# A change to a kernel

A Trainium2 kernel in raw Bass. Each change is traced through the code before it is run; then its result is given, and at the end why.

## The inputs

From the reference program:

~~~python
kernel_name = 'mk_audio_tower_d1_tok_audfeat256_r4_4c1b69'
~~~

The reference program's inputs, by name, type and shape:

~~~text
x: float32 [8, 4, 375]
L0_tok_W1: float32 [64, 4]
L0_tok_b1: float32 [64]
L0_tok_W2: float32 [64, 64]
L0_tok_b2: float32 [64]
L0_tok_W3: float32 [64, 4]
L0_tok_b3: float32 [64]
L0_tok_W4: float32 [64, 64]
L0_tok_b4: float32 [64]
L0_attn_edge_index: int32 [2, 16384]
L0_attn_edge_attr: float32 [16384, 3]
L0_attn_Wq: float32 [64, 64]
L0_attn_bq: float32 [64]
L0_attn_Wk: float32 [64, 64]
L0_attn_bk: float32 [64]
L0_attn_Wv: float32 [64, 64]
L0_attn_bv: float32 [64]
L0_attn_Wo: float32 [64, 64]
L0_attn_bo: float32 [64]
L0_attn_We: float32 [3, 8]
L0_attn_be: float32 [8]
L0_ffn_W_gat: float32 [64, 16]
L0_ffn_att_src: float32 [4, 4]
L0_ffn_att_dst: float32 [4, 4]
L0_ffn_b_gat: float32 [16]
L0_ffn_ln_gamma: float32 [16]
L0_ffn_ln_beta: float32 [16]
L0_ffn_W1: float32 [4, 64, 128]
L0_ffn_b1: float32 [4, 128]
L0_ffn_W2: float32 [4, 128, 64]
L0_ffn_b2: float32 [4, 64]
L0_ffn_edge_index: int32 [2, 262144]
~~~

## The kernel

This version passes the check below. Parts that the changes do not touch are left out, as marked.

~~~python
from contextlib import ExitStack
import numpy as np
import concourse.bass as bass
from concourse import mybir
F32 = mybir.dt.float32
F16 = mybir.dt.float16
BF16 = mybir.dt.bfloat16
I32 = mybir.dt.int32
ALU = mybir.AluOpType
ACT = mybir.ActivationFunctionType
AX = mybir.AxisListType.X
MAX_ALL = bass.bass_isa.ReduceOp.max
B, DIN, L, D = 8, 4, 375, 64
STEPS = 8
H, HD = 8, 8
M = B * L
P = 125
KT = L // P
NT = M // P
GH, EX = 4, 4
GF = GH * EX
HID = 2 * D
E_ATT = 16384
JA = E_ATT // 128
E_GAT = 262144
JG = E_GAT // 128
LAST = M - 1
EPS = 1e-5
NEG = -1e30
MAGIC = 12582912.0
CAP = 104
OWN_PARTS, OWN_KEEP = 4, 40
RANKS = 8
SLOTS = 128 * RANKS
SRC_BITS, TILE_BITS = 12, 5
SKIP = float(P * SLOTS + 72000)
SPLIT, LONG = 80, 96
GROUP = 64
PART, KEEP = 128, 48
NPART = JG // PART
KEPT = NPART * KEEP
HOTS = KEPT // 16
ATTR_AT = 8
FEW = 72
NO_SLOT = float(L * 128)
RES = 2 * GH + GF
Q_PART = (0, 0, 1, 0, 2, 1)
K_PART = (0, 1, 0, 2, 0, 1)
BIAS_ROW = 8 * len(Q_PART)
MAX_ROW = BIAS_ROW + 3
MAX_PARTS = 2
ONES_ROW = 3 * H
def constants():
# ... lines 54 to 63 left out
        for part in range(3):
# ... lines 65 to 71 left out
    fold = np.ascontiguousarray(np.tile(np.eye(32, dtype=np.float32), (4, 1))[:, :NT])
# ... lines 73 to 84 left out
def graph_transformer_block(nc, x, w_step, w_in, w_mix, w_c,
# ... lines 86 to 90 left out
    with ctx:
        def sb(name, shape, dt=F32):
            return ctx.enter_context(nc.sbuf_tensor(name, shape, dt))
        def sem(name):
            return ctx.enter_context(nc.semaphore(name))
        exchange = nc.dram_tensor("exchange", (P * SLOTS, 1), F32, kind="Internal").ap()
        node_rows = nc.dram_tensor("node_rows", (M, GF + GH), F32, kind="Internal").ap()
        beyond_few = nc.dram_tensor("beyond_few", (128, 1), F32, kind="Internal").ap()
        last_edges = nc.dram_tensor("last_edges", (L * 128, 1), F32, kind="Internal").ap()
        edge_rows = nc.dram_tensor("edge_rows", (P * CAP, RES), F32, kind="Internal").ap()
        ps = ctx.enter_context(nc.psum_tensor("ps", [128, 8, 512], F32))
        wstep = sb("wstep", [128, 128])
        win = sb("win", [6, 128])
        wmix = sb("wmix", [128, D])
        wc = sb("wc", [7, D])
# ... lines 106 to 124 left out
        part = sb("part", [128, 1])
# ... lines 126 to 130 left out
        big = sb("big", [128, 8, JG])
        def view(first, at, shape, dt=F32):
            n = int(np.prod(shape))
            flat = big[:, first:8, :].rearrange("p a b -> p (a b)")
            flat = flat[:, at:at + n] if dt is F32 else flat[:, at:at + n // 2].bitcast(dt)
            names = "abcd"[:len(shape)]
            if len(shape) == 1:
                return flat
            return flat.rearrange(f"p ({' '.join(names)}) -> p {' '.join(names)}", **dict(zip(names[1:], shape[1:])))
        h = sb("h", [128, NT, D])
        xn = sb("xn", [128, NT, D])
        sq = sb("sq", [128, NT, D])
# ... lines 143 to 193 left out
        member = sb("member", [128, CAP, NT])
        at_least = tok_x[:, :, :].rearrange("p a b -> p (a b)")[:, 0:NT * CAP].rearrange("p (t c) -> p t c", t=NT)
        spare = member[:, :, :].rearrange("p a b -> p (a b)")
        tgt_key, tgt_list, tgt_val, tgt_slot, tgt_new = (spare[:, k * JA:(k + 1) * JA] for k in range(5))
        tgt_no, tgt_j, tgt_slot_i = (spare[:, k * JA:(k + 1) * JA].bitcast(I32) for k in range(5, 8))
        endf = sb("endf", [128, 2, NT])
        end_idx = sb("end_idx", [128, NT], I32)
        has_real = sb("has_real", [128, NT])
        flags = sb("flags", [128, 5])
        clamped = sb("clamped", [128, NT])
        clampT = sb("clampT", [128, 128])
        got = state[:, :, :].rearrange("p a b -> p (a b)")[:, 0:CAP * (GF + GH)].rearrange(
            "p (c f) -> p c f", f=GF + GH)
# ... lines 207 to 216 left out
        ends = sb("ends", [128, NT, RES])
# ... lines 218 to 226 left out
        gnum = sb("gnum", [128, NT, GF])
        gsq = sb("gsq", [128, NT, GF])
        own_row = sb("own_row", [128, 1])
        gate = sb("gate", [128, NT, EX])
        hid = tok_x[:, 0:EX, :]
        yexp = view(0, 0, [NT, EX, D])
        wide = view(3, 0, [CAP * NT])
        res = view(5, 0, [CAP, RES])
# ... lines 235 to 243 left out
        vec = sem("vec")
# ... lines 245 to 270 left out
        centred = sem("centred")
        squared = sem("squared")
# ... lines 273 to 276 left out
        xn_ready = sem("xn_ready")
# ... lines 278 to 306 left out
        lists_ready = sem("lists_ready")
        hid_full = sem("hid_full")
        hid_ready = sem("hid_ready")
        y_full = sem("y_full")
        y_copied = sem("y_copied")
        exp_in = sem("exp_in")
        exp_out = sem("exp_out")
        res_ready = sem("res_ready")
        res_out = sem("res_out")
        ends_in = sem("ends_in")
        out_ready = sem("out_ready")
        out_done = sem("out_done")
        flags_ready = sem("flags_ready")
        flags_done = sem("flags_done")
        over_own = sem("over_own")
        over_ready = sem("over_ready")
# ... lines 323 to 327 left out
        g_ends_gathered = sem("g_ends_gathered")
# ... lines 329 to 338 left out
        class Own:
            def __init__(self, eng, own):
                self.eng, self.own, self.n = eng, own, 0
            def did(self, ins):
                ins.then_inc(self.own, 1)
                self.n += 1
            def settle(self):
                self.eng.wait_ge(self.own, self.n)
        def take(eng, s, n):
            eng.wait_ge(s, n)
            eng.sem_clear(s)
        def if_lists_overflowed(eng, body):
            eng.wait_ge(over_ready, 1)
            over = eng.value_load(over_i[0:1, 0:1], min_val=0, max_val=1)
            with eng.If(over > 0):
                with eng.Fori(0, E_GAT // GROUP) as i:
                    body(i)
        EARLY = 6
        N_CONSTS = 7
        N_WEIGHTS = 10
        HALF_U = ((0, 2), (64, 0))
        FIRST = [("qk", 0, 0), ("q0", 0, 0), ("k0", 0, 0), ("q1", 0, 0), ("k1", 0, 0), ("score", 0, 0), ("q2", 0, 0),
                 ("score", 1, 0), ("k2", 0, 0), ("score", 2, 0), ("q3", 0, 0), ("score", 3, 0), ("k3", 0, 0),
                 ("score", 4, 0), ("qk", 0, 1), ("score", 5, 0), ("v", 0, 0), ("score", 6, 0),
                 ("score", 7, 0), ("q0", 0, 1), ("k0", 0, 1), ("max0", 0, 0), ("q1", 0, 1), ("k1", 0, 1),
                 ("q2", 0, 1), ("k2", 0, 1), ("q3", 0, 1), ("k3", 0, 1)]
        ASIDE = [[("qk", 2), ("max1", 0)], [("norm1", -1), ("q0", 2)], [("k0", 2), ("onT", -1)], [("q1", 2), ("v", 1)],
                 [("k1", 2), ("out", -1)], [("q2", 2), ("norm0", 0)], [("k2", 2), ("max0", 1)], [("q3", 2), ("k3", 2)]]
        NOT_SHARED = ("score", "exp", "pv", "hist", "owner6", "owner7")
# ... lines 368 to 388 left out
        def shared(seq):
            return sum(kind not in NOT_SHARED for kind, _, _ in seq)
        N_FIRST, N_ZERO, N_TURN = shared(FIRST), shared(order(2, "hist", 0)), shared(order(2, "hist"))
        N_SIX = N_FIRST + N_ZERO + (B - 3) * N_TURN
        N_SEVEN = N_SIX + shared(order(1, "owner6"))
        N_SHARED = N_SEVEN + shared(order(0, "owner7"))
        def first_free_of(n):
            return (misc_free if n % 2 else first_free), n // 2 + 1
        def turns(eng, body):
            body(0, 0, N_FIRST, 2, "hist", 0)
            with eng.Fori(0, B // 2 - 2) as i:
                for par in (1, 0):
                    b = 2 * i + (2 - par)
                    body(b, par, (b - 1) * N_TURN + (N_FIRST + N_ZERO), 2, "hist")
            body(B - 3, 1, N_SIX - N_TURN, 2, "hist")
            body(B - 2, 0, N_SIX, 1, "owner6")
            body(B - 1, 1, N_SEVEN, 0, "owner7")
        @block.sync
        def _(sp):
            sp.dma_start(tgt_i[:, :], att_tgt).then_inc(tgt_in, 16)
            sp.dma_start(iota[:, :], c_iota).then_inc(tgt_in, 16)
            sp.dma_start(part[:, :], c_part).then_inc(tgt_in, 16)
            sp.dma_start(dst_i, gat_dst).then_inc(edges_in, 16)
            sp.dma_start(src_i, gat_src).then_inc(edges_in, 16)
            sp.wait_ge(zeros_set, 2)
            sp.dma_start(last_edges.rearrange("(p l) a -> p (l a)", p=P), own_tab[0:P, 0:KT * 128]).then_inc(last_zeroed, 16)
            sp.dma_start(exchange.rearrange("(p s) a -> p (s a)", p=P), own_tab[0:P, :]).then_inc(exchange_zeroed, 16)
            for a, b_ in ((wmix[:, :], w_mix), (wc[:, :], w_c)):
                sp.dma_start(a, b_).then_inc(mix_in, 16)
            for a, b_ in ((sel[:, :, :, :, :], c_sel), (ext[:, :, :], c_ext), (q_ones[:, :], c_q_ones), (fold[:, :], c_fold),
                          (eyeb[:, :], c_eyeb), (qk_scale[:, :], c_scale), (hot[:, :, :], c_hot)):
                sp.dma_start(a, b_).then_inc(consts_in, 16)
            for a, b_ in ((wqk[:, :], w_qk), (wv[:, :], w_v), (wo[:, :], w_o), (wgat[:, :], w_gat),
                          (w1s[:, :, :], w1), (w2s[:, :, :], w2), (b2s[:, :, :], b2.to_broadcast([128, EX, D])),
                          (lower[:, :], c_lower),
                          (we[:, :, :], w_e.rearrange("(o k) h -> o k h", o=1).to_broadcast([128, 4, H])),
                          (vecs[:, :, :], att_vec.rearrange("(o k) h -> o k h", o=1).to_broadcast([128, 5, GF]))):
                sp.dma_start(a, b_).then_inc(weights_in, 16)
            sp.wait_ge(tgt_listed, 1)
            sp.dma_start(beyond_few, tgt_list[:, FEW:FEW + 1]).then_inc(more_out, 16)
            sp.wait_ge(more_out, 16)
            sp.dma_start(more_row[0:1, :], beyond_few.rearrange("l a -> a l")).then_inc(more_in, 16)
            sp.wait_ge(last_written, 1)
            sp.dma_start(last[0:P, :, :], last_edges.rearrange("(k p l) a -> p k (l a)", k=KT, p=P)).then_inc(last_in, 16)
            with sp.Fori(0, B // 2) as i:
                for par in range(2):
                    for g, done in enumerate((max0_in, max1_in)):
                        sp.wait_ge(maxT_ready, 4 * i + 2 * par + g + 1)
                        for r in range(2):
                            for w in range(2):
                                to, at = 64 * w + MAX_ROW, (2 * w + r) * MAX_PARTS
                                sp.dma_start(qst[to:to + MAX_PARTS, par, 2 * g + r, :], maxT[at:at + MAX_PARTS, g, :]).then_inc(done, 16)
            sp.wait_ge(tab_ready, 1)
            sp.dma_start(node_rows.rearrange("(t p) f -> p t f", p=P), tab[0:P, :, :]).then_inc(tab_out, 16)
            sp.wait_ge(tab_out, 16)
            sp.dma_start(lastrow[:, :], node_rows[LAST:LAST + 1, :].to_broadcast([128, GF + GH])).then_inc(lastrow_in, 16)
            for n, c in enumerate((slice(0, SPLIT), slice(SPLIT, CAP))):
                sp.wait_ge(res_ready, n + 1)
                sp.dma_start(edge_rows.rearrange("(p c) f -> p c f", p=P)[:, c, :], res[0:P, c, :]).then_inc(res_out, 16)
            def group_in(i):
                take(sp, g_next, 1)
                for k, a in enumerate((gat_src, gat_dst)):
                    flat = a.rearrange("(o p) j -> o (p j)", o=1)
                    sp.dma_start(raw_i[:, k, :], flat[:, bass.ds(i * GROUP, GROUP)].to_broadcast([128, GROUP])).then_inc(g_raw_in, 16)
                take(sp, g_res, 1)
                sp.dma_start(edge_rows.rearrange("(p c) f -> p c f", p=P), res[0:P, :, :]).then_inc(g_res_out, 16)
            if_lists_overflowed(sp, group_in)
            sp.wait_ge(out_ready, 1)
            sp.dma_start(out.rearrange("b (k p) d -> p (b k) d", p=P), h[0:P, :, :]).then_inc(out_done, 16)
            sp.wait_ge(out_done, 16)
        @block.gpsimd
        def _(pool):
            pool.memset(xaug[:, :, :], 1.0).then_inc(zeros_set, 1)
            pool.wait_ge(zeros_set, 1)
            pool.memset(own_tab[:, :], 0.0).then_inc(zeros_set, 1)
            def write_last(first, end, done):
                for c in range(first, end):
                    pool.indirect_dma_start(
                        out=last_edges, out_offset=bass.IndirectOffsetOnAxis(ap=tgt_slot_i[:, c:c + 1], axis=0),
                        in_=tgt_val[:, c:c + 1], in_offset=None,
                        bounds_check=L * 128 - 1, oob_is_err=False).then_inc(done, 16)
            pool.wait_ge(tgt_slots_ready, 1)
            pool.wait_ge(last_zeroed, 16)
# ... lines 472 to 479 left out
            def gather_attributes():
                pool.wait_ge(last_ready, 1)
                for k in range(KT):
                    pool.indirect_dma_start(
                        out=attr[0:P, k, :], out_offset=None, in_=att_attr,
                        in_offset=bass.IndirectOffsetOnAxis(ap=last_i[0:P, k:k + 1], axis=0)).then_inc(attr_in, 16)
            pool.wait_ge(slots_ready, 1)
            pool.wait_ge(exchange_zeroed, 16)
# ... lines 488 to 495 left out
            pool.dma_start(own_tab[0:P, :], exchange.rearrange("(p s) a -> p (s a)", p=P)).then_inc(table_in, 16)
            def gather_rows(first, end, done):
                for c in range(first, end):
                    pool.indirect_dma_start(
                        out=got[0:P, c, :], out_offset=None, in_=node_rows,
                        in_offset=bass.IndirectOffsetOnAxis(ap=src_idx[0:P, c:c + 1], axis=0)).then_inc(done, 16)
            def gather_ends(done):
                for t in range(NT):
                    pool.indirect_dma_start(
                        out=ends[0:P, t, :], out_offset=None, in_=edge_rows,
                        in_offset=bass.IndirectOffsetOnAxis(ap=end_idx[0:P, t:t + 1], axis=0)).then_inc(done, 16)
            pool.wait_ge(lists_ready, 1)
            pool.wait_ge(tab_out, 16)
            gather_rows(0, SPLIT, gathered)
            gather_rows(SPLIT, LONG, gathered_late)
            pool.wait_ge(over_ready, 1)
            long_ = pool.value_load(over_i[0:1, 1:2], min_val=0, max_val=1)
            with pool.If(long_ > 0):
                gather_rows(LONG, CAP, long_in)
                pool.wait_ge(long_in, 16 * (CAP - LONG))
            pool.sem_inc(long_gathered, 1)
            pool.wait_ge(res_out, 32)
            gather_ends(ends_in)
            def landed(done, n, tell):
                pool.wait_ge(done, 16 * n)
                pool.dma_reset(range(done.num, done.num + 1))
                pool.sem_clear(done)
                pool.sem_inc(tell, 1)
            def group_rows(i):
                take(pool, g_lists, 1)
                gather_rows(0, GROUP, g_gathered)
                landed(g_gathered, GROUP, g_rows_in)
                take(pool, g_res_out, 16)
                gather_ends(g_ends_gathered)
                landed(g_ends_gathered, NT, g_ends_in)
            if_lists_overflowed(pool, group_rows)
        @block.tensor
        def _(pe):
            pe.wait_ge(tok_in, 64)
            for b in range(B):
# ... lines 536 to 552 left out
            def turn_xn(n):
                pe.wait_ge(xn_ready, n)
                for b in range(B):
                    for k in range(KT):
                        mm = pe.matmul(ps[0:D, b, k * P:(k + 1) * P], xn[0:P, b * KT + k, :], eye[0:P, 0:P],
                                       start=True, stop=True)
                    mm.then_inc(xT_done, 1)
# ... lines 560 to 617 left out
            def scores(c, par, k):
                base, pair = 64 * (k % 2), k // 2
                for t in range(KT):
                    mm = pe.matmul(ps[0:P, t, 0:L], qst[base:base + 64, par, pair, t * P:(t + 1) * P],
                                   kst[base:base + 64, par, pair, :], start=True, stop=True)
                mm.then_inc(score_full, 1)
# ... lines 624 to 637 left out
            def turn(b, par, n, ahead, extra, behind=1):
                for kind, k, off in order(ahead, extra, behind):
# ... lines 640 to 651 left out
                    elif kind == "exp":
                        pe.wait_ge(exp_done, b * H + k + 2)
                        if k in (0, H // 2):
                            pe.wait_ge(max1_in if k else max0_in, (b + 1) * (8 * H))
                        for t in range(KT):
                            mm = pe.matmul(ps[0:P, 3 + t, 0:L], kst[base:base + 64, par, pair, t * P:(t + 1) * P],
# ... lines 658 to 673 left out
            def gat(b):
                pe.wait_ge(xT_ready, B + b + 1)
                for t in range(b * KT, (b + 1) * KT):
                    mm = pe.matmul(ps[0:P, 7, t * GF:(t + 1) * GF], xT[0:D, t * P:(t + 1) * P], wgat[:, :],
                                   start=True, stop=True)
                mm.then_inc(gat_done, 1)
            for b in range(B):
                pe.wait_ge(xn_ready, b + 2)
                if b == 7:
                    pe.wait_ge(xT_ready, B + 1)
                for k in range(KT):
                    mm = pe.matmul(ps[0:D, b % 7, k * P:(k + 1) * P], xn[0:P, b * KT + k, :], eye[0:P, 0:P],
                                   start=True, stop=True)
                mm.then_inc(xT_done, 1)
                if b:
                    gat(b - 1)
            gat(B - 1)
            pe.wait_ge(lists_ready, 1)
            pe.matmul(ps[0:1, 6, 0:128], flags[:, 3:4], eye[:, :], start=True, stop=True)
            pe.matmul(ps[0:1, 6, 128:256], own_list[0:P, LONG:LONG + 1], eye[0:P, :], start=True,
                      stop=True).then_inc(flags_done, 1)
            pe.sem_inc(y_full, EX)
            def hidden(b, e):
                pe.matmul(ps[:, e, 0:L], w1s[:, e, :], xT[:, bass.ds(b * L, L)], start=True, stop=True).then_inc(hid_full, 1)
            def outputs(b, e):
                pe.wait_ge(y_copied, b * EX + e + 1)
                for k in range(KT):
                    mm = pe.matmul(ps[0:P, 4 + e, k * D:(k + 1) * D], hid[:, e, k * P:(k + 1) * P], w2s[:, e, :],
                                   start=True, stop=True)
                mm.then_inc(y_full, 1)
# ... lines 704 to 716 left out
        def _(act):
# ... lines 718 to 737 left out
            def norm_part(n):
                if n == 1:
                    act.wait_ge(centred, 1)
                    act.activation(sq[0:P, :, :], xn[0:P, :, :], ACT.Square).then_inc(squared, 1)
                act.wait_ge(var_ready, n)
                act.activation(stat[0:P, 3, :], stat[0:P, 2, :], ACT.Sqrt).then_inc(std_ready, 1)
                for b in range(B):
                    act.wait_ge(xT_done, (n - 1) * B + b + 1)
                    bank = b if n == 1 else b % 7
                    act.activation(xT[0:D, b * L:(b + 1) * L], ps[0:D, bank, 0:L], ACT.Copy).then_inc(xT_ready, 1)
            norm_part(1)
            def batch_in(b, par):
                act.activation(xb[0:D, par, :], xT[0:D, bass.ds(b * L, L)], ACT.Copy).then_inc(xb_ready, 1)
            def passed(kind, par, n, b, first=False, bank=7, free=misc_free):
                if kind == "qk":
                    act.wait_ge(misc_full, n + 1)
# ... lines 754 to 778 left out
            def row_stats(b, piece):
                for k in range(KT):
                    t = bass.ds(b * KT + k, 1)
                    row, scrap = h[0:P, t, :], sq[0:P, k, :]
                    row = row.rearrange("p a d -> p (a d)")
                    if piece == 0:
                        act.activation(scrap, row, ACT.Copy, scale=-1.0 / D, accum_out=stat[0:P, 0, t]).then_inc(stats_ready, 1)
                    else:
                        act.activation(scrap, row, ACT.Square, bias=stat[0:P, 0, t], accum_out=sums[0:P, t]).then_inc(stats_ready, 1)
            def turn(b, par, n, ahead, extra, behind=1):
                for kind, k, off in order(ahead, extra, behind):
# ... lines 790 to 817 left out
            def hidden(b):
                for e in range(EX):
                    act.wait_ge(hid_full, b * EX + e + 1)
                    act.wait_ge(y_full, b * EX + e + 1)
                    act.activation(hid[:, e, :], ps[:, e, 0:L], ACT.Gelu).then_inc(hid_ready, 1)
            with act.Fori(0, EARLY) as b:
                hidden(b)
            def exponentials(n, out_, in_):
                act.wait_ge(exp_in, n)
                act.activation(out_, in_, ACT.Exp).then_inc(exp_out, 1)
# ... lines 828 to 831 left out
            def group_exponentials(i):
                take(act, g_exp_in, 1)
                act.activation(expo[0:P, :, :, :], expo[0:P, :, :, :], ACT.Exp).then_inc(g_exp_out, 1)
                take(act, g_exp_in, 1)
                act.activation(wts[0:P, 0:2, :, :], wts[0:P, 0:2, :, :], ACT.Exp).then_inc(g_exp_out, 1)
            if_lists_overflowed(act, group_exponentials)
            exponentials(3, wts[0:P, :, :, :], wts[0:P, :, :, :])
            act.wait_ge(centred, 2)
            act.activation(gsq[0:P, :, :], gnum[0:P, :, :], ACT.Square).then_inc(squared, 1)
            act.wait_ge(var_ready, 3)
            act.activation(stat[0:P, 3, :], stat[0:P, 2, :], ACT.Sqrt).then_inc(std_ready, 1)
            exponentials(4, gate[0:P, :, :], gate[0:P, :, :])
        @block.vector
        def _(v):
            own = Own(v, vec)
            did, settle = own.did, own.settle
            def bc(ap, axis, shape):
                return ap.unsqueeze(axis).to_broadcast(shape)
            v.memset(state[:, :, :], 0.0).then_inc(state_zeroed, 1)
# ... lines 851 to 905 left out
            v.wait_ge(more_own, 1)
            v.tensor_scalar(more_i[:, :], more_top[:, :], 0.0, None, ALU.is_gt).then_inc(more_ready, 1)
            settle()
            for r in range(KEEP // 8):
# ... lines 910 to 969 left out
            def hot_block(i, par):
                v.tensor_tensor(hot_own[:, par, 0:P, :], bc(own_h[:, bass.ds(i * 16, 16)], 1, [128, P, 16]),
                                hot[:, 0:P, :], ALU.is_equal)
                v.tensor_tensor(hot_tile[:, par, :, :], bc(tile_h[:, bass.ds(i * 16, 16)], 1, [128, 32, 16]),
                                hot[:, 0:32, :], ALU.is_equal).then_inc(hot_ready, 1)
# ... lines 975 to 978 left out
            settle()
            did(v.tensor_scalar(lastf[0:P, 1, :], lastf[0:P, 0, :], 0.0, None, ALU.is_gt))
            v.tensor_scalar(last_i[0:P, :], lastf[0:P, 0, :], -1.0, 0.0, ALU.add, ALU.max).then_inc(last_ready, 1)
            v.memset(vv[:, :, :, :], 0.0)
            v.memset(xb[D:D + 1, :, :], 1.0)
            v.memset(onT[D:D + 1, :], 1.0).then_inc(ones_set, 1)
            def normalise(n, squares_n, x_, c_, width, mean_row):
                r3 = [P, NT, width]
                did(v.tensor_reduce(stat[0:P, 0, :], x_, AX, ALU.add))
                settle()
                did(v.tensor_scalar(stat[0:P, 1, :], stat[0:P, 0, :], 1.0 / width, None, ALU.mult))
                settle()
                v.tensor_tensor(c_, x_, bc(stat[0:P, 1, :], 2, r3), ALU.subtract).then_inc(centred, 1)
                v.wait_ge(squared, squares_n)
                did(v.tensor_reduce(stat[0:P, 0, :], mean_row, AX, ALU.add))
                settle()
                v.tensor_scalar(stat[0:P, 2, :], stat[0:P, 0, :], 1.0 / width, EPS, ALU.mult, ALU.add).then_inc(var_ready, 1)
                v.wait_ge(std_ready, n)
                did(v.reciprocal(stat[0:P, 1, :], stat[0:P, 3, :]))
                settle()
                ins = v.tensor_tensor(c_, c_, bc(stat[0:P, 1, :], 2, r3), ALU.mult)
                return ins
            v.wait_ge(h_ready, 3)
            normalise(1, 1, h[0:P, :, :], xn[0:P, :, :], D, sq[0:P, :, :]).then_inc(xn_ready, 1)
            v.wait_ge(attr_in, 16 * KT)
            v.wait_ge(weights_in, 16 * N_WEIGHTS)
            for k in range(KT):
                for i in range(3):
                    did(v.scalar_tensor_tensor(out=bias[0:P, k, :], in0=we[0:P, i, :], scalar=attr[0:P, k, i:i + 1],
                                               in1=we[0:P, 3, :] if i == 0 else bias[0:P, k, :],
# ... lines 1009 to 1012 left out
            def three_parts(out_parts, value, left, last_sem):
                did(v.tensor_copy(out_parts(0), value))
                settle()
                did(v.tensor_tensor(left, value, out_parts(0), ALU.subtract))
                settle()
                did(v.tensor_copy(out_parts(1), left))
                settle()
                v.tensor_tensor(out_parts(2), left, out_parts(1), ALU.subtract).then_inc(last_sem, 1)
            three_parts(lambda c: bparts[0:P, :, :, c], bias[0:P, :, :], nrest[0:P, :, :], bparts_ready)
            v.wait_ge(biasT_done, 1)
# ... lines 1023 to 1030 left out
            def quarter_round(r):
                best = [own_some[:, q * OWN_KEEP + 8 * r:q * OWN_KEEP + 8 * r + 8] for q in range(OWN_PARTS)]
                for q in range(OWN_PARTS):
                    did(v.max(best[q], quarters[q]))
                settle()
                for q in range(OWN_PARTS):
                    did(v.match_replace(quarters[q], best[q], quarters[q], -1.0))
                settle()
            def owner_round(c):
                did(v.max(own_list[0:P, c:c + 8], own_some))
                settle()
                did(v.match_replace(own_some, own_list[0:P, c:c + 8], own_some, -1.0))
                settle()
            def decode(ready):
                did(v.tensor_scalar(own_list[0:P, :], own_list[0:P, :], 0.0, None, ALU.max))
                settle()
                did(v.tensor_copy(own_int[0:P, :], own_list[0:P, :]))
                did(v.tensor_scalar(keep[0:P, :], own_list[0:P, :], 0.0, None, ALU.is_le))
                settle()
                did(v.tensor_scalar(own_tmp_i[0:P, 0, :], own_int[0:P, :], SRC_BITS, 2 ** TILE_BITS - 1,
                                    ALU.logical_shift_right, ALU.bitwise_and))
                did(v.tensor_scalar(own_tmp_i[0:P, 1, :], own_int[0:P, :], 2 ** SRC_BITS - 1, None, ALU.bitwise_and))
                settle()
                did(v.scalar_tensor_tensor(out=seg[0:P, :], in0=keep[0:P, :], scalar=-64.0, in1=own_tmp_i[0:P, 0, :],
                                           op0=ALU.mult, op1=ALU.add))
                did(v.tensor_scalar(src_idx[0:P, :], own_tmp_i[0:P, 1, :], -1.0, 0.0, ALU.add, ALU.max))
                settle()
                yield
                did(v.memset(keep[0:P, 0:1], 0.0))
                did(v.tensor_tensor(keep[0:P, 1:CAP], seg[0:P, 1:CAP], seg[0:P, 0:CAP - 1], ALU.is_equal))
                did(v.tensor_tensor(member[0:P, :, :], bc(seg[0:P, :], 2, [P, CAP, NT]),
                                    bc(iota[0:P, 0:NT], 1, [P, CAP, NT]), ALU.is_equal))
                yield
                did(v.tensor_tensor(at_least[0:P, :, :], bc(seg[0:P, :], 1, [P, NT, CAP]),
                                    bc(iota[0:P, 0:NT], 2, [P, NT, CAP]), ALU.is_ge))
                settle()
                yield
                did(v.tensor_scalar(keep[0:P, :], keep[0:P, :], -1.0, -NEG, ALU.add, ALU.mult))
                did(v.tensor_reduce(endf[0:P, 0, :], at_least[0:P, :, :], AX, ALU.add))
                did(v.tensor_scalar(own_row[0:P, :], part[0:P, :], float(CAP) / RANKS, None, ALU.mult))
                settle()
                did(v.tensor_tensor(has_real[0:P, 0:NT - 1], endf[0:P, 0, 0:NT - 1], endf[0:P, 0, 1:NT], ALU.is_gt))
                did(v.tensor_scalar(has_real[0:P, NT - 1:NT], endf[0:P, 0, NT - 1:NT], 0.0, None, ALU.is_gt))
                did(v.tensor_scalar(endf[0:P, 1, :], endf[0:P, 0, :], -1.0, 0.0, ALU.add, ALU.max))
                settle()
                yield
                v.tensor_scalar(end_idx[0:P, :], endf[0:P, 1, :], own_row[0:P, 0:1], None, ALU.add).then_inc(ready, 1)
            def owner_steps():
                v.wait_ge(table_in, 16)
                for r in range(OWN_KEEP // 8):
                    quarter_round(r)
                    yield
                did(v.tensor_reduce(flags[0:P, 1:2], own_tab[0:P, :], AX, ALU.max))
                for c in range(0, CAP, 8):
                    owner_round(c)
                    if c % 40 == 32:
                        yield
                did(v.tensor_reduce(flags[0:P, 2:3], own_some, AX, ALU.max))
                settle()
                did(v.tensor_reduce(flags[:, 3:4], flags[:, 0:3], AX, ALU.max))
                settle()
                did(v.tensor_tensor(flags[:, 3:4], flags[:, 3:4], flags[:, 4:5], ALU.max))
                settle()
                v.sem_inc(flags_ready, 1)
                yield
                yield from decode(lists_ready)
            owner_work = owner_steps()
            def make_parts(b, written):
                v.wait_ge(*written)
                v.tensor_tensor(rest[:, :], qk32[:, :], parts[:, 0, :], ALU.subtract).then_inc(cut, 1)
                v.wait_ge(cut, 2 * b + 1)
                v.tensor_copy(parts[:, 1, :], rest[:, :]).then_inc(cut, 1)
                v.wait_ge(cut, 2 * b + 2)
                v.tensor_tensor(parts[:, 2, :], rest[:, :], parts[:, 1, :], ALU.subtract).then_inc(parts_ready, 1)
            def passed(kind, par, n, b, bank=7, free=misc_free):
                if kind == "qk":
# ... lines 1107 to 1111 left out
                elif kind in ("max0", "max1"):
# ... lines 1113 to 1117 left out
                    v.wait_ge(ncut, 2 * b + g + 1)
                    v.tensor_tensor(low, top, high, ALU.subtract).then_inc(negmax_ready, 1)
                    v.wait_ge(misc_full, n + 1)
                    v.tensor_copy(maxT[:, g, :], ps[0:MAX_PARTS * H // 2, bank, 0:L]).then_inc(maxT_ready, 1)
# ... lines 1122 to 1139 left out
            def maxima(c, k):
                v.wait_ge(score_full, c * H + k + 1)
                v.tensor_reduce(negmax[0:P, :, k], ps[0:P, 0:3, 0:L], AX, ALU.max, negate=True).then_inc(max_done, 1)
# ... lines 1143 to 1184 left out
            def by_head(ap):
                return ap.rearrange("p t (h e) -> p t h e", h=GH)
# ... lines 1187 to 1201 left out
            def target_scores():
                for g in range(GH):
                    did(v.tensor_tensor(wide3, member[0:P, :, :], bc(adst[0:P, :, g], 1, [P, CAP, NT]), ALU.mult))
                    settle()
                    did(v.tensor_reduce(adst_e[0:P, :, g], wide3, AX, ALU.add))
                    settle()
            target_scores()
            def expert_outputs(b):
                for e in range(EX):
                    v.wait_ge(y_full, b * EX + e + EX + 1)
                    v.tensor_tensor(yexp[0:P, bass.ds(b * KT, KT), e, :],
                                    ps[0:P, 4 + e, 0:KT * D].rearrange("p (k d) -> p k d", k=KT),
                                    bc(b2s[0:P, e, :], 1, [P, KT, D]), ALU.add).then_inc(y_copied, 1)
            v.sem_inc(y_copied, EX)
            with v.Fori(0, EARLY) as b:
# ... lines 1217 to 1223 left out
            def clamped_scores():
                did(v.tensor_tensor(e_clamp, adst[0:P, :, :], bc(lastrow[0:P, GF:GF + GH], 1, r4), ALU.add))
                did(v.tensor_scalar(endf[0:P, 0, :], clamped[0:P, :], 0.0, None, ALU.is_gt))
                settle()
                did(v.scalar_tensor_tensor(out=e_clamp, in0=e_clamp, scalar=0.2, in1=e_clamp, op0=ALU.mult, op1=ALU.max))
                did(v.tensor_scalar(endf[0:P, 0, :], endf[0:P, 0, :], -1.0, -NEG, ALU.add, ALU.mult))
                settle()
                did(v.tensor_tensor(e_clamp, e_clamp, bc(endf[0:P, 0, :], 2, r4), ALU.add))
                settle()
                did(v.tensor_tensor(mask, e_self, e_clamp, ALU.max))
            clamped_scores()
            def edge_sums(c0, c1, ask_exp):
                n, c = c1 - c0, slice(c0, c1)
                d0 = max(c0, 1)
                d, before = slice(d0, c1), slice(d0 - 1, c1 - 1)
                def so_far(ap, start):
                    return ap[:, c0 - 1:c0] if c0 else start
                did(v.tensor_tensor(score[0:P, c, :], got[0:P, c, GF:GF + GH], adst_e[0:P, c, :], ALU.add))
# ... lines 1242 to 1269 left out
            def ask_exp(n):
                v.sem_inc(exp_in, 1)
                v.wait_ge(exp_out, n)
            v.wait_ge(gathered, 16 * SPLIT)
            edge_sums(0, SPLIT, lambda: ask_exp(1))
            v.sem_inc(res_ready, 1)
            v.wait_ge(gathered_late, 16 * (LONG - SPLIT))
            v.wait_ge(long_gathered, 1)
            edge_sums(SPLIT, CAP, lambda: ask_exp(2))
            v.sem_inc(res_ready, 1)
            with v.Fori(EARLY, B) as b:
                expert_outputs(b)
            v.wait_ge(ends_in, 16 * NT)
            settle()
            def ask_group_exp():
                settle()
                v.sem_inc(g_exp_in, 1)
                take(v, g_exp_out, 1)
            r4 = [P, NT, GH]
# ... lines 1289 to 1406 left out
            did(v.reciprocal(e_real, e_real))
            settle()
            did(v.tensor_tensor(by_head(gnum[0:P, :, :]), by_head(gnum[0:P, :, :]), bc(e_real, 3, r44), ALU.mult))
            settle()
            did(v.tensor_tensor(gnum[0:P, :, :], gnum[0:P, :, :], bc(vecs[0:P, 2, :], 1, r16), ALU.add))
            settle()
            did(normalise(3, 2, gnum[0:P, :, :], gnum[0:P, :, :], GF, gsq[0:P, :, :]))
            settle()
            did(v.tensor_tensor(gnum[0:P, :, :], gnum[0:P, :, :], bc(vecs[0:P, 3, :], 1, r16), ALU.mult))
            settle()
            did(v.tensor_tensor(gnum[0:P, :, :], gnum[0:P, :, :], bc(vecs[0:P, 4, :], 1, r16), ALU.add))
            settle()
            did(v.tensor_reduce(s1[0:P, :, :], gnum[0:P, :, :].rearrange("p t (h e) -> p t e h", h=GH), AX, ALU.add))
# ... lines 1420 to 1432 left out
            did(v.tensor_tensor(ties, ties, first, ALU.mult))
            v.tensor_tensor(gate[0:P, :, :], sc, bc(stat[0:P, 0, :], 2, [P, NT, EX]), ALU.subtract).then_inc(exp_in, 1)
            settle()
            did(v.tensor_tensor(beats, beats, ties, ALU.add))
# ... lines 1437 to 1444 left out
            did(v.tensor_reduce(stat[0:P, 0, :], gate[0:P, :, :], AX, ALU.add))
            settle()
            did(v.reciprocal(stat[0:P, 1, :], stat[0:P, 0, :]))
            settle()
            did(v.tensor_tensor(gate[0:P, :, :], gate[0:P, :, :], bc(stat[0:P, 1, :], 2, [P, NT, EX]), ALU.mult))
            settle()
            v.wait_ge(y_copied, B * EX + EX)
            for e in range(EX):
                did(v.tensor_tensor(yexp[0:P, :, e, :], yexp[0:P, :, e, :], bc(gate[0:P, :, e], 2, [P, NT, D]), ALU.mult))
            settle()
            for e in range(EX):
                ins = v.tensor_tensor(h[0:P, :, :], h[0:P, :, :], yexp[0:P, :, e, :], ALU.add)
                if e < EX - 1:
                    did(ins)
                    settle()
                else:
                    ins.then_inc(out_ready, 1)
_ARGS = ("x", "w_step", "w_in", "w_mix", "w_c", "att_tgt", "att_attr", "w_qk", "w_v", "w_o", "w_e",
         "w_gat", "att_vec", "w1", "b2", "w2", "gat_src", "gat_dst")
def layouts(x, L0_tok_W1, L0_tok_b1, L0_tok_W2, L0_tok_b2, L0_tok_W3, L0_tok_b3, L0_tok_W4, L0_tok_b4,
            L0_attn_edge_index, L0_attn_edge_attr, L0_attn_Wq, L0_attn_bq, L0_attn_Wk, L0_attn_bk, L0_attn_Wv,
            L0_attn_bv, L0_attn_Wo, L0_attn_bo, L0_attn_We, L0_attn_be, L0_ffn_W_gat, L0_ffn_att_src,
            L0_ffn_att_dst, L0_ffn_b_gat, L0_ffn_ln_gamma, L0_ffn_ln_beta, L0_ffn_W1, L0_ffn_b1, L0_ffn_W2,
            L0_ffn_b2, L0_ffn_edge_index):
    cat = np.concatenate
    z = np.zeros((D, D), np.float32)
    step = cat([cat([L0_tok_W2.T, z], 1), cat([z, L0_tok_W2.T], 1)], 0)
    one_half = cat([L0_tok_W1.T, L0_tok_b1[None], L0_tok_b2[None]], 0)
    wv = np.zeros((D + 1, H, HD + 1), np.float32)
    wv[:D, :, :HD] = L0_attn_Wv.reshape(D, H, HD)
    wv[D, :, :HD] = L0_attn_bv.reshape(H, HD)
    wv[D, :, HD] = 1
    w1 = cat([L0_ffn_W1, L0_ffn_b1[:, None, :]], 1)
    return {
        "x": x,
        "w_step": step,
        "w_in": cat([one_half, one_half], 1),
        "w_mix": cat([L0_tok_W4.T, L0_tok_W4.T], 0),
        "w_c": cat([L0_tok_W3.T, L0_tok_b3[None], L0_tok_b4[None], L0_tok_b4[None]], 0),
        "att_tgt": L0_attn_edge_index[1].reshape(128, JA),
        "att_attr": L0_attn_edge_attr,
        "w_qk": cat([cat([L0_attn_Wq, L0_attn_bq[None]], 0), cat([L0_attn_Wk, L0_attn_bk[None]], 0)], 1),
        "w_v": wv.reshape(D + 1, (HD + 1) * H),
        "w_o": cat([L0_attn_Wo, L0_attn_bo[None]], 0),
        "w_e": cat([L0_attn_We, L0_attn_be[None]], 0),
        "w_gat": L0_ffn_W_gat,
        "att_vec": np.stack([L0_ffn_att_src.reshape(-1), L0_ffn_att_dst.reshape(-1), L0_ffn_b_gat,
                             L0_ffn_ln_gamma, L0_ffn_ln_beta]),
        "w1": np.transpose(w1, (1, 0, 2)),
        "b2": L0_ffn_b2[None],
        "w2": np.transpose(L0_ffn_W2, (1, 0, 2)),
        "gat_src": L0_ffn_edge_index[0].reshape(128, JG),
        "gat_dst": L0_ffn_edge_index[1].reshape(128, JG),
    }
def kernel(**inputs):
# ... lines 1500 to 1505 left out
    for name, a in laid.items():
        a = np.ascontiguousarray(a)
        arrays[f"in_{name}"] = a
        args[name] = nc.dram_tensor(f"in_{name}", a.shape, mybir.dt.from_np(a.dtype), kind="ExternalInput").ap()
    out = nc.dram_tensor("out_dram", (B, L, D), F32, kind="ExternalOutput").ap()
# ... lines 1511 to 1514 left out
~~~

## The check

Each version is built for the chip and then run in the instruction-level simulator with its race detector on. The run must end, and the outputs must be finite and agree with the reference within bounds. A version can fail by a data race, a semaphore race, a deadlock, NaN or inf, wrong values, a read of memory that it has not written, or a refusal by the build. The simulator fills memory that was never written with NaN and refuses most reads of bytes that still belong to an earlier tile.

## Change 1, to the kernel above

~~~diff
--- before.py
+++ after.py
@@ -35,6 +35,7 @@
 SRC_BITS, TILE_BITS = 12, 5
 SKIP = float(P * SLOTS + 72000)
 SPLIT, LONG = 80, 96
+UPPER = 12
 GROUP = 64
 PART, KEEP = 128, 48
 NPART = JG // PART
@@ -313,6 +314,7 @@
         exp_out = sem("exp_out")
         res_ready = sem("res_ready")
         res_out = sem("res_out")
+        res_late_out = sem("res_late_out")
         ends_in = sem("ends_in")
         out_ready = sem("out_ready")
         out_done = sem("out_done")
@@ -353,7 +355,7 @@
             with eng.If(over > 0):
                 with eng.Fori(0, E_GAT // GROUP) as i:
                     body(i)
-        EARLY = 6
+        EARLY = 7
         N_CONSTS = 7
         N_WEIGHTS = 10
         HALF_U = ((0, 2), (64, 0))
@@ -442,9 +444,11 @@
             sp.dma_start(node_rows.rearrange("(t p) f -> p t f", p=P), tab[0:P, :, :]).then_inc(tab_out, 16)
             sp.wait_ge(tab_out, 16)
             sp.dma_start(lastrow[:, :], node_rows[LAST:LAST + 1, :].to_broadcast([128, GF + GH])).then_inc(lastrow_in, 16)
-            for n, c in enumerate((slice(0, SPLIT), slice(SPLIT, CAP))):
-                sp.wait_ge(res_ready, n + 1)
-                sp.dma_start(edge_rows.rearrange("(p c) f -> p c f", p=P)[:, c, :], res[0:P, c, :]).then_inc(res_out, 16)
+            by_owner = edge_rows.rearrange("(p c) f -> p c f", p=P)
+            sp.wait_ge(res_ready, 1)
+            sp.dma_start(by_owner[:, 0:SPLIT, :], res[0:P, 0:SPLIT, :]).then_inc(res_out, 16)
+            sp.wait_ge(res_ready, 2)
+            sp.dma_start(by_owner[:, SPLIT:CAP, :], res[0:P, SPLIT:CAP, :]).then_inc(res_late_out, 16)
             def group_in(i):
                 take(sp, g_next, 1)
                 for k, a in enumerate((gat_src, gat_dst)):
@@ -453,9 +457,11 @@
                 take(sp, g_res, 1)
                 sp.dma_start(edge_rows.rearrange("(p c) f -> p c f", p=P), res[0:P, :, :]).then_inc(g_res_out, 16)
             if_lists_overflowed(sp, group_in)
-            sp.wait_ge(out_ready, 1)
-            sp.dma_start(out.rearrange("b (k p) d -> p (b k) d", p=P), h[0:P, :, :]).then_inc(out_done, 16)
-            sp.wait_ge(out_done, 16)
+            for half in range(2):
+                t = slice(half * NT // 2, (half + 1) * NT // 2)
+                sp.wait_ge(out_ready, half + 1)
+                sp.dma_start(out.rearrange("b (k p) d -> p (b k) d", p=P)[:, t, :], h[0:P, t, :]).then_inc(out_done, 16)
+            sp.wait_ge(out_done, 32)
         @block.gpsimd
         def _(pool):
             pool.memset(xaug[:, :, :], 1.0).then_inc(zeros_set, 1)
@@ -499,8 +505,8 @@
                     pool.indirect_dma_start(
                         out=got[0:P, c, :], out_offset=None, in_=node_rows,
                         in_offset=bass.IndirectOffsetOnAxis(ap=src_idx[0:P, c:c + 1], axis=0)).then_inc(done, 16)
-            def gather_ends(done):
-                for t in range(NT):
+            def gather_ends(first, end, done):
+                for t in range(first, end):
                     pool.indirect_dma_start(
                         out=ends[0:P, t, :], out_offset=None, in_=edge_rows,
                         in_offset=bass.IndirectOffsetOnAxis(ap=end_idx[0:P, t:t + 1], axis=0)).then_inc(done, 16)
@@ -514,8 +520,10 @@
                 gather_rows(LONG, CAP, long_in)
                 pool.wait_ge(long_in, 16 * (CAP - LONG))
             pool.sem_inc(long_gathered, 1)
-            pool.wait_ge(res_out, 32)
-            gather_ends(ends_in)
+            pool.wait_ge(res_out, 16)
+            gather_ends(UPPER, NT, ends_in)
+            pool.wait_ge(res_late_out, 16)
+            gather_ends(0, UPPER, ends_in)
             def landed(done, n, tell):
                 pool.wait_ge(done, 16 * n)
                 pool.dma_reset(range(done.num, done.num + 1))
@@ -526,7 +534,7 @@
                 gather_rows(0, GROUP, g_gathered)
                 landed(g_gathered, GROUP, g_rows_in)
                 take(pool, g_res_out, 16)
-                gather_ends(g_ends_gathered)
+                gather_ends(0, NT, g_ends_gathered)
                 landed(g_ends_gathered, NT, g_ends_in)
             if_lists_overflowed(pool, group_rows)
         @block.tensor
@@ -688,7 +696,7 @@
                 if b:
                     gat(b - 1)
             gat(B - 1)
-            pe.wait_ge(lists_ready, 1)
+            pe.wait_ge(flags_ready, 1)
             pe.matmul(ps[0:1, 6, 0:128], flags[:, 3:4], eye[:, :], start=True, stop=True)
             pe.matmul(ps[0:1, 6, 128:256], own_list[0:P, LONG:LONG + 1], eye[0:P, :], start=True,
                       stop=True).then_inc(flags_done, 1)
@@ -836,8 +844,6 @@
                 act.activation(wts[0:P, 0:2, :, :], wts[0:P, 0:2, :, :], ACT.Exp).then_inc(g_exp_out, 1)
             if_lists_overflowed(act, group_exponentials)
             exponentials(3, wts[0:P, :, :, :], wts[0:P, :, :, :])
-            act.wait_ge(centred, 2)
-            act.activation(gsq[0:P, :, :], gnum[0:P, :, :], ACT.Square).then_inc(squared, 1)
             act.wait_ge(var_ready, 3)
             act.activation(stat[0:P, 3, :], stat[0:P, 2, :], ACT.Sqrt).then_inc(std_ready, 1)
             exponentials(4, gate[0:P, :, :], gate[0:P, :, :])
@@ -982,14 +988,19 @@
             v.memset(vv[:, :, :, :], 0.0)
             v.memset(xb[D:D + 1, :, :], 1.0)
             v.memset(onT[D:D + 1, :], 1.0).then_inc(ones_set, 1)
-            def normalise(n, squares_n, x_, c_, width, mean_row):
+            def normalise(n, x_, c_, width, mean_row):
                 r3 = [P, NT, width]
                 did(v.tensor_reduce(stat[0:P, 0, :], x_, AX, ALU.add))
                 settle()
                 did(v.tensor_scalar(stat[0:P, 1, :], stat[0:P, 0, :], 1.0 / width, None, ALU.mult))
                 settle()
                 v.tensor_tensor(c_, x_, bc(stat[0:P, 1, :], 2, r3), ALU.subtract).then_inc(centred, 1)
-                v.wait_ge(squared, squares_n)
+                if n == 1:
+                    v.wait_ge(squared, 1)
+                else:
+                    v.wait_ge(centred, 2)
+                    did(v.tensor_tensor(mean_row, c_, c_, ALU.mult))
+                    settle()
                 did(v.tensor_reduce(stat[0:P, 0, :], mean_row, AX, ALU.add))
                 settle()
                 v.tensor_scalar(stat[0:P, 2, :], stat[0:P, 0, :], 1.0 / width, EPS, ALU.mult, ALU.add).then_inc(var_ready, 1)
@@ -999,7 +1010,7 @@
                 ins = v.tensor_tensor(c_, c_, bc(stat[0:P, 1, :], 2, r3), ALU.mult)
                 return ins
             v.wait_ge(h_ready, 3)
-            normalise(1, 1, h[0:P, :, :], xn[0:P, :, :], D, sq[0:P, :, :]).then_inc(xn_ready, 1)
+            normalise(1, h[0:P, :, :], xn[0:P, :, :], D, sq[0:P, :, :]).then_inc(xn_ready, 1)
             v.wait_ge(attr_in, 16 * KT)
             v.wait_ge(weights_in, 16 * N_WEIGHTS)
             for k in range(KT):
@@ -1091,9 +1102,11 @@
                 settle()
                 did(v.tensor_tensor(flags[:, 3:4], flags[:, 3:4], flags[:, 4:5], ALU.max))
                 settle()
-                v.sem_inc(flags_ready, 1)
                 yield
                 yield from decode(lists_ready)
+                did(v.tensor_scalar(endf[0:P, 1, 0:1], endf[0:P, 0, UPPER:UPPER + 1], float(SPLIT), None, ALU.is_gt))
+                settle()
+                v.tensor_tensor(flags[0:P, 3:4], flags[0:P, 3:4], endf[0:P, 1, 0:1], ALU.max).then_inc(flags_ready, 1)
             owner_work = owner_steps()
             def make_parts(b, written):
                 v.wait_ge(*written)
@@ -1279,6 +1292,10 @@
             v.sem_inc(res_ready, 1)
             with v.Fori(EARLY, B) as b:
                 expert_outputs(b)
+            v.wait_ge(y_copied, B * EX + EX)
+            for e in range(1, EX):
+                did(v.tensor_tensor(yexp[0:P, :, e, :], yexp[0:P, :, e, :], yexp[0:P, :, 0, :], ALU.subtract))
+            did(v.tensor_tensor(h[0:P, :, :], h[0:P, :, :], yexp[0:P, :, 0, :], ALU.add))
             v.wait_ge(ends_in, 16 * NT)
             settle()
             def ask_group_exp():
@@ -1410,7 +1427,7 @@
             settle()
             did(v.tensor_tensor(gnum[0:P, :, :], gnum[0:P, :, :], bc(vecs[0:P, 2, :], 1, r16), ALU.add))
             settle()
-            did(normalise(3, 2, gnum[0:P, :, :], gnum[0:P, :, :], GF, gsq[0:P, :, :]))
+            did(normalise(3, gnum[0:P, :, :], gnum[0:P, :, :], GF, gsq[0:P, :, :]))
             settle()
             did(v.tensor_tensor(gnum[0:P, :, :], gnum[0:P, :, :], bc(vecs[0:P, 3, :], 1, r16), ALU.mult))
             settle()
@@ -1448,17 +1465,17 @@
             settle()
             did(v.tensor_tensor(gate[0:P, :, :], gate[0:P, :, :], bc(stat[0:P, 1, :], 2, [P, NT, EX]), ALU.mult))
             settle()
-            v.wait_ge(y_copied, B * EX + EX)
-            for e in range(EX):
-                did(v.tensor_tensor(yexp[0:P, :, e, :], yexp[0:P, :, e, :], bc(gate[0:P, :, e], 2, [P, NT, D]), ALU.mult))
-            settle()
-            for e in range(EX):
-                ins = v.tensor_tensor(h[0:P, :, :], h[0:P, :, :], yexp[0:P, :, e, :], ALU.add)
-                if e < EX - 1:
-                    did(ins)
+            for half in range(2):
+                t = slice(half * NT // 2, (half + 1) * NT // 2)
+                for e in range(1, EX):
+                    did(v.tensor_tensor(yexp[0:P, t, e, :], yexp[0:P, t, e, :], bc(gate[0:P, t, e], 2, [P, NT // 2, D]), ALU.mult))
+                for e in range(1, EX):
                     settle()
-                else:
-                    ins.then_inc(out_ready, 1)
+                    ins = v.tensor_tensor(h[0:P, t, :], h[0:P, t, :], yexp[0:P, t, e, :], ALU.add)
+                    if e < EX - 1:
+                        did(ins)
+                    else:
+                        ins.then_inc(out_ready, 1)
 _ARGS = ("x", "w_step", "w_in", "w_mix", "w_c", "att_tgt", "att_attr", "w_qk", "w_v", "w_o", "w_e",
          "w_gat", "att_vec", "w1", "b2", "w2", "gat_src", "gat_dst")
 def layouts(x, L0_tok_W1, L0_tok_b1, L0_tok_W2, L0_tok_b2, L0_tok_W3, L0_tok_b3, L0_tok_W4, L0_tok_b4,
~~~

### Trace

1. The diff, hunk by hunk.
- `UPPER = 12` is a new constant, and `res_late_out` is a new semaphore.
- `EARLY` goes from 6 to 7, which moves the expert loop bounds.
- sp: the late `res` columns now increment `res_late_out`. The output DMA is split into two halves over `h`, with `out_ready` 1 and 2 and `out_done` 32.
- pool: `gather_ends` takes a range. Tiles 12..23 go after `res_out` 16, tiles 0..11 after `res_late_out` 16. The group path uses the full range.
- pe: the wait before the flags matmul moves from `lists_ready` to `flags_ready`.
- act: the second Square (`gsq`) and its `centred` wait go.
- vector: `normalise` squares on its own engine for n=3. `flags_ready` moves past `decode`, with a new test on `endf` folded into `flags`.
- vector: `yexp` e=1..3 become differences from e=0, and `yexp` 0 is added to `h` early. The final mix runs in two halves over e=1..3.

2. `EARLY = 7`. Act runs `hidden(b)` for b=0..6 in `with act.Fori(0, EARLY)`, and vector runs b=0..6, then b=7 in `v.Fori(EARLY, B)`. `y_full` starts at EX=4 by `pe.sem_inc(y_full, EX)`. Vector's wait at b=0, e=0 is 5, at b=6, e=3 it is 32, and at b=7, e=3 it is 36 = 4 + 32. `outputs` waits for `y_copied` b*4+e+1: 1 at the start, after vector's `sem_inc(y_copied, EX)`, and 32 at b=7, e=3, when 4+28=32 is met once b=6 is copied. Can act stand at an exponential while vector needs b=7? Vector reaches b=7 only after both `ask_exp` calls, so act has served exp 1 and 2. PE's expert loops and act's second loop are left out. Act and vector use the shared constant as far as printed, and the counters do not depend on the split point.

3. Is `yexp` safe for a seventh early batch? `yexp` takes 24*4*64 = 6144 floats per partition, exactly `big` rows 0..2. `wide` begins at row 3 and `res` at row 5. Batch 6 writes only tiles 18..20 inside that region, so no printed view overlaps it.

4. The split of `edge_rows`. The order of tiles in a list comes from `v.max` in `owner_round`, which takes the largest keys first, with the tile in the bits above `SRC_BITS`; `endf[t]` counts `seg >= t`. Lists therefore run from high tile to low, and `endf` falls with t. Tile t gathers row p*CAP + max(endf[t]-1, 0), taking `own_row` as p*CAP. For t >= 12 the row is at most `endf[12]-1`. If `endf[12]` is 80 the last column is 79, inside `slice 0:SPLIT`. With 0 members the column is 0, also written by the first DMA. The test `is_gt` SPLIT sends exactly the longer lists to the overflow flag.

5. Does the early gather race with the late DMA into columns 80..103? The DMA on sp and the gathers on pool are unordered now: pool waits only for `res_out` 16. The bytes are disjoint while `endf[12] <= 80`. A list has 104 slots and the upper tiles are half of 24, so about half of a list is the usual count; over 80 would need a very lopsided list. A detector that took the whole `edge_rows` as read would object. The passing code puts several scatters into `last_edges` in flight in `write_last` with no wait between them, each naming the whole tensor, which speaks for real addresses, though those share one queue. This remains a risk, not a finding.

6. Counts on these semaphores. `res_out` gets one 16 and pool waits 16; `res_late_out` likewise. The Trainium skill says only the full count of a DMA proves landing, and that two DMAs in flight on one semaphore can fill each other's count; here each has its own. `ends_in` gets 12*16 + 12*16 = 384 and vector waits 16*24 = 384. Any overwrite of `res` in the group path follows vector's `ends_in` wait, which follows both DMAs. Whether a hidden line waits for `res_out` 32 cannot be seen in group_sums; the printed waits need none.

7. `flags_ready`. Increments: one, on the last `tensor_tensor`. It follows the `lists_ready` increment on the same engine, so PE's `own_list` read is still after the decode's settled writes. PE reads `flags[:, 3:4]` on 128 partitions. Rows 125..127 come from the earlier `flags[:, 3:4]` writes, which are settled before the yield. The 0:P rewrite reads `flags` settled and `endf[0:P, 1, 0:1]` after `settle()`. Does the generator lose a step? The yields are the same number; the added lines run in the resume that formerly ended it. Unless its consumer stops before that resume, which would also have lost `lists_ready`, they are emitted.

8. Is the scratch write to `endf[0:P, 1, 0:1]` ordered with the op before it? `v.tensor_scalar(end_idx[0:P, :], endf[0:P, 1, :], ...)` increments `ready`, is not `did`, and the next instruction writes element 0 of its input with no wait. This is write after read on one strict FIFO engine. The later op's first write comes after its own pass through the pipe, and its predecessor started reading first; the skill's measured stale cases are reads after writes only. The 24-element read is short. `hot_block` also relies on vector order by signalling two writes with one increment. The value that `end_idx` needs is therefore taken in order. A detector that demanded a wait for such a pair would flag it. The printed code has no plain twin of this pair, so a small risk stays.

9. Does anything later need the lost `endf[.,1,0]`? `clamped_scores` rewrites row 0 and printed code reads row 1 only for `end_idx`. `has_real` is separate. The value written is 0 or 1; 0 does not raise a positive-leftover test, the threshold itself being unprinted.

10. `normalise(3)`. `centred` receives one from n=1 and one from n=3, so `v.wait_ge(centred, 2)` is met by the subtraction just issued and orders the square's read of `c_`. `gsq` is then written, `did`, settled, and reduced. For n=1, `squared` 1 still comes from `norm_part`. Act still waits `var_ready` 3 before Sqrt, and that third increment follows as before. Removing act's `centred` wait takes nothing else away, because `var_ready` 3 is later.

11. The early differences. `v.wait_ge(y_copied, 36)` is 4 + 32, met after b=7. The three subtractions write slots 1..3 and read slot 0; the add to `h` also only reads slot 0. All are `did`, and `settle()` follows `ends_in`. Is the algebra right? Gates are divided by their sum through `reciprocal(stat[0:P, 1, :])`, so they sum to 1 and y0 + sum g_e (y_e - y0) equals the old mix up to rounding.

12. The halves: t is 0..11, then 12..23. `bc(gate[0:P, t, e], 2, [P, 12, D])` matches `yexp[0:P, t, e, :]`. Each add is preceded by `settle()`, covering the multiplies and the previous add. The third add increments `out_ready` to 1, and sp reads `h` tiles 0..11 while vector touches 12..23 only. The second reaches 2. `(b k)` has stride P*D throughout since 3*125 = 375, so slicing it is legal. `out_done` reaches 32 and sp waits for all of it.

13. Weighing. Nothing printed gives a wrong count, value or deadlock. The riskiest new access is the early gather against the late DMA into `edge_rows`; it closes only while `endf[0:P, 0, UPPER:UPPER + 1]` is at most SPLIT, which keeps the columns below SPLIT, and provided real addresses are compared. Second is the unsettled scratch write to `endf`, ordered by the engine. The forecast is that this version passes, with a data race as the likeliest alternative.

Verdict before the run: it passes the check (chance of passing: 75 in 100).

### Result

The version failed with a data race.

~~~text
RaceCondition: Single-core race (core 0)
WRITE(endf) without proper synchronization with prior op READ(endf) which is DVE instruction #777, but this WRITE is only synchronized with DVE instructions through #776.
Prior Instruction I-5786 : DVE TensorScalarPtr out=[dt.int32@end_idx_set:[[24, 125], [1, 24]]] in=[dt.float32@endf_set+24:[[48, 125], [1, 24]], dt.float32@own_row_set:[[1, 125], [1, 1]]] op0=AluOpType.add reverse0=False op1=AluOpType.bypass reverse1=False apply_transpose=False is_tensor_scalar_addr=False is_scalar_tensor_tensor=False is_tensor_tensor_scan=False negate_second_output=False  update:S[lists_ready]++1
Current Instruction I-5787 : DVE TensorScalarPtr out=[dt.float32@endf_set+24:[[48, 125], [1, 1]]] in=[dt.float32@endf_set+12:[[48, 125], [1, 1]], 80] op0=AluOpType.is_gt reverse0=False op1=AluOpType.bypass reverse1=False apply_transpose=False is_tensor_scalar_addr=False is_scalar_tensor_tensor=False is_tensor_tensor_scan=False negate_second_output=False  update:S[vec]++1
~~~

## Trying a fix

Step 8 found this pair. Instruction #777 (I-5786) reads `endf[0:P, 1, :]` and updates `lists_ready`; I-5787 writes its first element at `endf_set+24`, synchronized only through #776. `settle()` cannot count #777; a wait on `lists_ready` does, and orders later rewrites too.

~~~diff
--- before.py
+++ after.py
@@ -1105,4 +1105,5 @@
                 yield
                 yield from decode(lists_ready)
+                v.wait_ge(lists_ready, 1)
                 did(v.tensor_scalar(endf[0:P, 1, 0:1], endf[0:P, 0, UPPER:UPPER + 1], float(SPLIT), None, ALU.is_gt))
                 settle()
~~~

The wait holds the scratch write until the `end_idx` instruction has completed, and its own increment meets the count of 1, so it cannot deadlock. No count changes. What remains is what the first fault hid: the early gather from `edge_rows` beside the late write to columns 80..103, if the detector takes whole tensors, and a left-out waiter on the moved `flags_ready`. Passing is more likely than not. Chance of passing: 72 in 100.

The patched version passed the check.

The run confirms that the wait closes the reported pair, and no second fault showed; it was not run on a chip. The patch cures the fault with a real order, giving up only the overlap of `end_idx` with the test. Putting the scratch value in `flags[0:P, 1:2]`, whose printed reader is settled by then, would mend this pair too. The early gather passed with this input, which does not prove it for every list.

## Why change 1 failed

The rule comes from the message: a write after a read between two instructions of the Vector engine needs a wait or an explicit drain that covers the reader. Before the change, the `end_idx` instruction was the last of `owner_steps`, and no printed op outside `decode` rewrote row 1.

On a chip. Harm is unclear. The Trainium skill's VectorE page measures stale data for a read after a write, and says that an op which is not held starts before the pipe is empty. It does not settle a write after a read. Element 0 is the first element that the reader takes, so damage looks unlikely; not run.

The trace in hindsight. Step 8 named the exact pair and then closed it: "The value that `end_idx` needs is therefore taken in order." It assumed that FIFO issue orders a read before the next op's write for the checker. Its support from `hot_block` did not carry over, since two disjoint writes with one increment say nothing about overwriting an input.

"The printed code has no plain twin of this pair" holds for a pair without a wait, but it passed over one that has a wait. In `target_scores`, the `tensor_reduce` that reads `wide3` is `did` and followed by `settle()` before the next trip overwrites `wide3`; that trip does not read the reduce's result. Between those two ops the wait covers a pure write after read.

Step 5's suspicion, the early gather from `edge_rows` beside the late DMA into it, was not borne out. The patched version keeps that pair and passed. The run tested one set of inputs.

To carry over. When an op is added in raw Bass after one that increments a semaphore other than the engine's own counter, check whether it overwrites an input of that op. If so, look for a wait that covers the op: one on that other semaphore, or one on an increment that comes only after the op has completed. A `settle()` that counts only ops before it does not cover it, and on the Vector engine the race check does not accept engine order in place of a wait or an explicit drain.
